# A change to a kernel

A Trainium2 kernel in raw Bass. Each change is traced through the code before it is run; then its result is given, and at the end why.

## The inputs

The reference program's inputs, by name, type and shape:

~~~text
x: float32 [32, 64, 128]
ctx_1024: float32 [32, 1601, 128]
mask_BxSxS2_bf1: bool [32, 64, 1601]
L0_xattn_Wq: float32 [128, 128]
L0_xattn_bq: float32 [128]
L0_xattn_Wk: float32 [128, 128]
L0_xattn_bk: float32 [128]
L0_xattn_Wv: float32 [128, 128]
L0_xattn_bv: float32 [128]
L0_xattn_Wo: float32 [128, 128]
L0_xattn_bo: float32 [128]
L0_attn_Wq: float32 [128, 128]
L0_attn_bq: float32 [128]
L0_attn_Wk: float32 [2, 128, 128]
L0_attn_bk: float32 [2, 128]
L0_attn_Wv: float32 [2, 128, 128]
L0_attn_bv: float32 [2, 128]
L0_attn_Wo: float32 [128, 128]
L0_attn_bo: float32 [128]
L0_attn_ln_g: float32 [128]
L0_attn_ln_b: float32 [128]
L0_ffn_gate_w: float32 [8, 128]
L0_ffn_expert_bias: float32 [8]
L0_ffn_w_up: float32 [8, 512, 128]
L0_ffn_w_down: float32 [8, 128, 512]
~~~

## The kernel

This version passes the check below. Parts that the changes do not touch are left out, as marked.

~~~python
from contextlib import ExitStack
import concourse.bass as bass
from concourse import mybir
F32 = mybir.dt.float32
BF16 = mybir.dt.bfloat16
U8 = mybir.dt.uint8
U16 = mybir.dt.uint16
I32 = mybir.dt.int32
ALU = mybir.AluOpType
ACT = mybir.ActivationFunctionType
AX = mybir.AxisListType
P = 128
NB, SQ, SK, D = 32, 64, 1601, 128
NH = 16
DH = D // NH
NPAIR = NH // 2
TOK = NB * SQ
NT = TOK // P
# ... lines 19 to 24 left out
M_SLICE = slice(49, 85, 7)
# ... lines 26 to 37 left out
E, I = 8, 512
# ... lines 39 to 44 left out
LATE_WEIGHTS = [
    ("x_bv", [P, 1], False), ("x_wo", [P, D], False), ("x_bo", [P, D], True),
    ("w5", [P, 5 * D], False), ("b5", [P, 5 * D], True), ("blocks", [P, D], False),
    ("ln_g", [P, 1], False), ("ln_b", [P, 1], False), ("a_wo", [P, D], False), ("a_bo", [P, D], True),
# ... lines 49 to 52 left out
class QueryPhase:
    def __init__(self, nc, ctx, drams, keep, room):
        self.nc, self.d, self.keep, self.room = nc, drams, keep, room
        sb = lambda n, s, d: ctx.enter_context(nc.sbuf_tensor(n, s, d))
        sem = lambda n: ctx.enter_context(nc.semaphore(n))
        self.wq, self.bq, self.bqs = sb("wq", [P, D], F32), sb("bq", [P, 1], F32), sb("bqs", [P, 1], F32)
        self.stats, self.mv = sb("stats", [P, NT, 6], F32), sb("mv", [P, NT, 2], F32)
        self.eps_t, self.expo, self.rstd = sb("eps_t", [P, NT], F32), sb("expo", [P, NT], F32), sb("rstd", [P, NT], F32)
# ... lines 61 to 70 left out
        self.fmin_done, self.fsum_done, self.ok_done, self.okm_done, self.flag_done, self.cst = (
            sem("fmin_done"), sem("fsum_done"), sem("ok_done"), sem("okm_done"), sem("flag_done"), sem("cst"))
# ... lines 73 to 77 left out
    def load_x(self, sp):
# ... lines 79 to 84 left out
        sp.dma_start(x_sb[:, 4:NT, :], xv[:, 4:NT, :]).then_inc(self.x_in[1], 16)
# ... lines 86 to 94 left out
    def gpsimd(self, pool, meanwhile):
        nc = self.nc
        pool.memset(self.keep["ones_f"][:, :], 1.0).then_inc(self.cst, 1)
        pool.memset(self.eps_t[:, :], EPS).then_inc(self.cst, 1)
        pool.memset(self.expo[:, :], -0.5).then_inc(self.cst, 1)
        pool.wait_ge(self.cst, 3)
        for n, (t0, t1) in enumerate(((0, 4), (4, NT))):
            meanwhile(n)
            pool.wait_ge(self.var_done, t1)
            nc.gpsimd.tensor_tensor(self.rstd[:, t0:t1], self.mv[:, t0:t1, 1], self.eps_t[:, t0:t1], ALU.add)\
                .then_inc(self.cst, 1)
            pool.wait_ge(self.cst, 4 + n)
            nc.gpsimd.tensor_tensor(self.rstd[:, t0:t1], self.rstd[:, t0:t1], self.expo[:, t0:t1], ALU.pow)\
                .then_inc(self.rstd_done, 1)
    def vector(self, dve):
        nc, x_sb, xn = self.nc, self.keep["x_sb"], self.room["xn"]
        for n, (t0, t1) in enumerate(((0, 4), (4, NT))):
# ... lines 112 to 118 left out
        nc.vector.tensor_scalar(self.bqs[:, :], self.bq[:, :], DH ** -0.5, None, ALU.mult).then_inc(self.bqs_done, 1)
        nc.vector.tensor_copy(self.keep["ident_b"][:, :], self.keep["ident"][:, :]).then_inc(self.identb_done, 1)
        for n, (t0, t1) in enumerate(((0, 4), (4, NT))):
            dve.wait_ge(self.rstd_done, n + 1)
            for t in range(t0, t1):
                nc.vector.tensor_scalar(xn[:, t * D:(t + 1) * D], x_sb[:, t, :], self.mv[:, t, 0:1],
                                        self.rstd[:, t:t + 1], ALU.subtract, ALU.mult).then_inc(self.xn_done, 1)
        qf, rest = self.room["qf"], self.rest
        for g in range(4):
            s = slice(512 * g, 512 * g + 512)
# ... lines 129 to 141 left out
    def check_mask(self, dve):
# ... lines 143 to 147 left out
        nc.vector.scalar_tensor_tensor(out=self.ok_b[:, :], in0=self.fsum[:, :], scalar=257.0 * self.piece,
                                       in1=self.ok_a[:, :], op0=ALU.is_equal, op1=ALU.mult).then_inc(self.ok_done, 1)
# ... lines 150 to 173 left out
    def tensor(self, pe, g):
# ... lines 175 to 180 left out
        for t in range(4 * g, 4 * g + 4):
            last = nc.tensor.transpose(ps_t[g % 2][:, (t % 4) * P:(t % 4 + 1) * P], xn[:, t * D:(t + 1) * D],
# ... lines 183 to 189 left out
    def count_true(self, pe):
        pe.wait_ge(self.ok_done, 3)
        pe.wait_ge(self.cst, 1)
# ... lines 193 to 202 left out
LOADS = {-47: "ctx", -28: "k_write", -26: "k_read", -5: "m_rows"}
# ... lines 204 to 224 left out
        if b is not None and (kind, b, n) not in PRIMED:
# ... lines 226 to 240 left out
def cross_attention(nc, keep, drams, w, late_in):
# ... lines 242 to 244 left out
    with ExitStack() as ctx:
        sb = lambda n, s, d: ctx.enter_context(nc.sbuf_tensor(n, s, d))
        psb = lambda n: ctx.enter_context(nc.psum_tensor(n, [P, 512], F32))
        sem = lambda n: ctx.enter_context(nc.semaphore(n))
        wk, wv, bk = sb("wk", [P, D], F32), sb("wv", [P, D], F32), sb("bk", [P, 1], F32)
# ... lines 250 to 279 left out
        score = ctx.enter_context(nc.psum_tensor("score", [P, 2, 512], F32))
        maxps = [ctx.enter_context(nc.psum_tensor(f"maxps{i}", [P, 2, 512], F32)) for i in range(2)]
        pvps, misc = psb("pvps"), psb("misc")
        query = QueryPhase(nc, ctx, drams, keep, {
# ... lines 284 to 290 left out
        cst, ones_in, xb_done = sem("cst1"), [sem(f"ones_in{i}") for i in range(NB3)], sem("xb_done")
# ... lines 292 to 294 left out
        v_done, v_evac = sem("v_done"), sem("v_evac")
# ... lines 296 to 328 left out
        def rows_of(j):
            return slice(ROW0 + j, ROW0 + j + 15 * ROW_STEP + 1, ROW_STEP)
# ... lines 331 to 335 left out
        def sync_program(sp):
# ... lines 337 to 384 left out
            with sp.If(query.all_true(sp)):
# ... lines 386 to 388 left out
                for pos in range(FIRST, LAST):
# ... lines 390 to 393 left out
                    for off, what in LOADS.items():
                        b = batch_at(pos, off)
                        if b is None or (b < 2 and what in ("k_write", "k_read")) or (what == "ctx" and b < NB3):
                            continue
                        if what == "ctx":
                            sp.wait_ge(v_done, (b - NB3 + 1) * 4)
# ... lines 400 to 410 left out
            with sp.Else():
                def body(b, r, half, known):
                    if known != 0:
                        sp.wait_ge(v_done, b * 4)
# ... lines 415 to 436 left out
        def pool_program(pool):
# ... lines 438 to 492 left out
            for t in range(NT):
                last = nc.gpsimd.tensor_tensor(keep["x_sb"][:, t, :], keep["x_sb"][:, t, :], w["x_bo"][:, :], ALU.add)
            last.then_inc(xb_done, 1)
            pool.wait_ge(xb_done, 1)
            for g in range(NE):
                pool.wait_ge(e_var, 4 * g + 4)
                mine = slice(4 * g, 4 * g + 4)
                nc.gpsimd.tensor_tensor(query.rstd[:, mine], query.mv[:, mine, 1], query.eps_t[:, mine], ALU.add)\
# ... lines 501 to 504 left out
        def scalar_program(act):
# ... lines 506 to 521 left out
            def early(kind, g):
                if kind == "att":
                    if g == 0:
                        act.wait_ge(late_in, LATE)
                        act.wait_ge(v_done, NB * 4)
# ... lines 527 to 589 left out
        def vector_program(dve):
# ... lines 591 to 595 left out
            def split_m(b, first):
# ... lines 597 to 605 left out
                nc.vector.tensor_scalar(at(0), heads(mx), -1.0, None, ALU.mult).then_inc(m_chain, 1)
                dve.wait_ge(m_chain, b * 4 + 2)
                nc.vector.scalar_tensor_tensor(out=heads(mrest), in0=heads(mx), scalar=-1.0, in1=at(0),
                                               op0=ALU.mult, op1=ALU.subtract).then_inc(m_chain, 1)
# ... lines 610 to 613 left out
            def evac_v(b, g, p, used):
                t0, t1 = VG[g]
                n = keys_of(t1 - 1)
                dve.wait_ge(v_done, b * 4 + (g + 1))
# ... lines 618 to 626 left out
            def norm_o(b, r, p):
# ... lines 628 to 631 left out
                for a in range(2):
                    dst = att[64 * p:64 * p + 64, bass.ds(r * D, D)].rearrange("q (p a d) -> q p a d", a=2, d=DH)
                    nc.vector.tensor_tensor(
                        dst[:, :, a, :], back[64 * a:64 * a + 64, :, a * DH:(a + 1) * DH],
                        rec[64 * a:64 * a + 64, :].unsqueeze(2).to_broadcast([64, NPAIR, DH]),
                        ALU.mult).then_inc(att_done, 1)
            def early(kind, g):
                if kind == "sum":
                    if g == 0:
                        dve.wait_ge(xb_done, 1)
                        dve.wait_ge(v_done, NB * 4)
                    dve.wait_ge(e_wo_ps, g + 1)
                    nc.vector.tensor_tensor(x_sb[:, 4 * g:4 * g + 4, :], e_wo_bank.rearrange("p (t d) -> p t d", d=D),
                                            x_sb[:, 4 * g:4 * g + 4, :], ALU.add).then_inc(e_sum, 1)
# ... lines 646 to 651 left out
                else:
                    dve.wait_ge(e_rstd, g + 1)
                    for t in e_tiles(g):
                        last = nc.vector.tensor_scalar(ctxT[1][:, t * P:(t + 1) * P], x_sb[:, t, :],
                                                       query.mv[:, t, 0:1], query.rstd[:, t:t + 1],
                                                       ALU.subtract, ALU.mult)
                    last.then_inc(e_xn, 1)
            nc.vector.memset(tiny[:, :], 1e-9).then_inc(cst, 1)
# ... lines 660 to 665 left out
            last.then_inc(cst, 1)
# ... lines 667 to 685 left out
            with dve.Else():
                def body(b, r, half, known):
# ... lines 688 to 708 left out
                    for t in range(KT):
                        n = keys_of(t)
                        for h in range(2):
                            at = lambda a: a[0:n, :].rearrange("k (h q) -> k h q", q=SQ)
                            hs = slice(h * 512, h * 512 + 512)
# ... lines 714 to 730 left out
        def tensor_program(pe):
# ... lines 732 to 737 left out
            def v_proj(b, g, buf):
# ... lines 739 to 743 left out
                last.then_inc(v_done, 1)
            def max_step(b, s, buf, queries, first):
# ... lines 746 to 751 left out
                for a in range(2):
                    rows = slice(64 * a, 64 * a + 64)
                    for side in range(2):
                        pair = 2 * quad + side
                        last = nc.tensor.matmul(maxps[s % 2][64 * side:64 * side + 64, a, 0:w], queries[rows, pair, :],
                                                kst[buf][rows, pair, lo:lo + w], start=True, stop=True)
# ... lines 758 to 764 left out
            def scores(b, t, buf, queries, into=score):
                n = keys_of(t)
                for pair in range(NPAIR):
                    for a in range(2):
                        rows = slice(64 * a, 64 * a + 64)
                        last = nc.tensor.matmul(into[0:n, a, pair * SQ:(pair + 1) * SQ],
                                                kst[buf][rows, pair, t * P:t * P + n], queries[rows, pair, :],
# ... lines 772 to 839 left out
            with pe.If(query.all_true(pe)):
# ... lines 841 to 870 left out
                def value_tile(tile):
                    if 0 <= tile < TILES:
                        b, t = divmod(tile, KT)
                        p_v(b, t, b % 2, tile % NPR, b == 0)
                pe.wait_ge(cst, 2)
                for pos in range(FIRST, LAST):
                    for tile in SCORES_AT.get(pos, (pos,)):
                        score_tile(tile)
                    for tile in values_at(pos):
                        value_tile(tile)
                    other(pos)
                    maxima(pos)
                    for kind, g in EARLY_PE.get(pos, ()):
                        early(kind, g)
            with pe.Else():
                def body(b, r, half, known):
                    prev = ("v", 0, 1) if known == 0 else ("o", b - 1, 0)
                    work = [("k", j) for j in range(NCH)] + [("v", g) for g in range(4)]
                    if known == 1:
                        pe.wait_ge(ctx_in[0], 32)
                    for kind, n in work[NCH + 2:] if known == 0 else work[NCH:] if known == 1 else work:
                        evacuated(pe, *prev)
                        if kind == "k":
                            k_proj(b, b, n, 0)
                        else:
                            v_proj(b, n, 0)
                        prev = (kind, b, n)
                    pe.wait_ge(cst, 2)
                    keys_in(pe, b)
                    pe.wait_ge(qe_in, b * 96 + 96)
                    pe.wait_ge(m_zeroed, b * 16 + 16)
                    if not isinstance(b, int):
                        pe.sem_inc(max_begun, 1)
                    for s in range(16):
                        max_step(b, s, 0, qe, known == 0)
                    evacuated(pe, *prev)
                    m_rows(b)
                    evacuated(pe, "m", b, 0)
                    for h in range(2):
                        if h:
                            pe.wait_ge(fill_evac, b * 2 + 1)
                        nc.tensor.matmul(misc[:, :], m_ones[:, h, :], mrows[:, :, :], start=True, stop=True)\
                            .then_inc(fill_done, 1)
                    pe.wait_ge(m_in, b * 16 + 16)
                    for t in range(KT):
                        if not (known == 0 and t == 0):
                            pe.wait_ge(exp_done, b * KT + t)
                        scores(b, t, 0, qe)
                        p_v(b, t, 0, t % 2, known == 0)
                    pe.wait_ge(fill_evac, b * 2 + 2)
                    o_back(b)
                pe.wait_ge(sel_done, 4)
                batches(pe, body)
                for pos in EARLY_PE:
                    for kind, g in EARLY_PE[pos]:
                        early(kind, g)
        block = ctx.enter_context(nc.Block())
        @block.sync
        def _(sp):
            sync_program(sp)
        @block.gpsimd
        def _(pool):
            pool_program(pool)
        @block.scalar
        def _(act):
            scalar_program(act)
        @block.vector
        def _(dve):
            vector_program(dve)
        @block.tensor
        def _(pe):
            tensor_program(pe)
def self_attention(nc, w, keep, load_expert):
    (x_sb, att, xnT, xn1, xn3T, logit, ident, late_in) = keep
    NG, GT = 4, 4
    QK, VV = 3 * D, 2 * D
    G8 = QK // DH
    with ExitStack() as ctx:
        sb = lambda n, s: ctx.enter_context(nc.sbuf_tensor(n, s, F32))
        psb = lambda n: ctx.enter_context(nc.psum_tensor(n, [P, 512], F32))
# ... lines 951 to 957 stand in the diff
        state = sb("state", [P, NT, 2 * D])
        qT = sb("qT", [P, TOK])
        on, onT = xn1, attT
        stats, mv = sb("stats1", [P, 3, NT, 6]), sb("mv1", [P, 3, NT, 2])
        rstd, epsv, minus_half = sb("rstd1", [P, 3, NT]), sb("epsv", [P, GT]), sb("minus_half", [P, GT])
        wsum = sb("wsum", [P, 5 * D])
        psT = [psb(f"psT{i}") for i in range(2)]
        psM = [psb(f"psM{i}") for i in range(2)]
        psQ, psV = psb("psQ"), psb("psV")
        psG = [psb(f"psG{i}") for i in range(2)]
        t_done, t_evac = sem("t_done"), sem("t_evac")
        m_done, m_evac = sem("m_done"), sem("m_evac")
        p_done, y_done, v_copied, v_done = sem("p_done"), sem("y_done"), sem("v_copied"), sem("vv_done")
        stat_done, var_done, rstd_done = sem("stat1"), sem("var1"), sem("rstd1_done")
        eps_add = sem("eps_add")
        n_done, cst, x1b_done, wsum_done = sem("n_done"), sem("cst2"), sem("x1b_done"), sem("wsum_done")
        th_done, w_done, sq_done, ss_done, root_done, nrm_add, inv_done, k_ready = (
            sem("th_done"), sem("w_done"), sem("sq_done"), sem("ss_done"), sem("root_done"), sem("nrm_add"),
            sem("inv_done"), sem("k_ready"))
        g_done, st1, state_done = sem("g_done"), sem("st1"), sem("state_done")
        gate_done, logit_done = sem("gate_done"), sem("logit_done")
        block = ctx.enter_context(nc.Block())
        q_of = lambda t: (psQ, psG[0])[t % 2]
        v_of = lambda t: (psV, psG[1])[t % 2]
        g_of = lambda t: (psG[0], psG[1], psQ, psV)[t % 4]
        o_of = lambda g: (psM[0], psM[1], psG[0], psG[1])[g]
        cols = lambda t: slice(t * P, (t + 1) * P)
        tiles = lambda g: range(GT * g, GT * g + GT)
        grp = lambda g: slice(GT * g, GT * g + GT)
        nth = lambda rnd, g: 0 if rnd == 0 else 1 + (rnd - 1) * NG + g
        T_Q, T_ON, T_X3 = 2, 2 + NG, 2 + 2 * NG
        @block.sync
        def _(sp):
            for p in range(2):
                load_expert(sp, p, p)
        @block.gpsimd
# ... lines 994 to 1002 stand in the diff
                    pool.wait_ge(var_done, (n + 1) * GT)
                    nc.gpsimd.tensor_tensor(rstd[:, rnd, grp(g)], mv[:, rnd, grp(g), 1], epsv[:, :], ALU.add)\
                        .then_inc(eps_add, 1)
                    pool.wait_ge(eps_add, n + 1)
                    nc.gpsimd.tensor_tensor(rstd[:, rnd, grp(g)], rstd[:, rnd, grp(g)], minus_half[:, :], ALU.pow)\
                        .then_inc(rstd_done, 1)
            rstds(0)
# ... lines 1010 to 1021 stand in the diff
                    last = nc.gpsimd.tensor_tensor(x_sb[:, t, :], x_sb[:, t, :], w["a_bo"][:, :], ALU.add)
                last.then_inc(x1b_done, 1)
            rstds(1)
            rstds(2)
        @block.scalar
        def _(act):
            act.wait_ge(late_in, LATE)
            def out_of_psT(n, dst, scale=None, bias=None):
                act.wait_ge(t_done, n + 1)
                if bias is None:
                    nc.scalar.activation(dst, psT[n % 2][:, :], ACT.Copy).then_inc(t_evac, 1)
                elif scale is None:
                    nc.scalar.activation(dst, psT[n % 2][:, :], ACT.Identity, bias=bias).then_inc(t_evac, 1)
                else:
                    nc.scalar.activation(dst, psT[n % 2][:, :], ACT.Identity, bias=bias, scale=scale).then_inc(t_evac, 1)
            part = lambda a, g: a[:, 512 * g:512 * g + 512]
            out_of_psT(0, part(attT, NG - 1), bias=w["x_bv"][:, 0:1])
            def square(g):
                act.wait_ge(w_done, g + 1)
                if g >= 2:
                    act.wait_ge(ss_done, g - 1)
                nc.scalar.activation(sq[:, g % 2, :, :], y[:, grp(g), :], ACT.Square, bias=1.0).then_inc(sq_done, 1)
            for g in range(NG):
# ... lines 1045 to 1051 stand in the diff
                if g:
                    square(g - 1)
                if g == 1:
                    out_of_psT(1, part(xnT, NG - 1))
            square(NG - 1)
            for g in range(NG):
                act.wait_ge(ss_done, g + 1)
                nc.scalar.activation(nrm[:, grp(g), :], ss[:, grp(g), :], ACT.Sqrt).then_inc(root_done, 1)
            for g in range(NG):
                out_of_psT(T_Q + g, part(qT, g))
            for g in range(NG):
                out_of_psT(T_ON + g, part(onT, g), scale=w["ln_g"][:, 0:1], bias=w["ln_b"][:, 0:1])
            for g in range(NG):
                out_of_psT(T_X3 + g, part(xn3T, g))
        @block.vector
        def _(dve):
            dve.wait_ge(late_in, LATE)
            for j in range(5):
                last = nc.vector.tensor_tensor(wsum[:, cols(j)], w["w5"][:, cols(j)], ident[:, :], ALU.add)
            last.then_inc(wsum_done, 1)
            def statistics(rnd, g, src):
                n = nth(rnd, g)
                for t in tiles(g):
                    nc.vector.bn_stats(stats[:, rnd, t, :], src(t)).then_inc(stat_done, 1)
                dve.wait_ge(stat_done, (n + 1) * GT)
                for t in tiles(g):
                    nc.vector.bn_aggr(mv[:, rnd, t, :], stats[:, rnd, t, :]).then_inc(var_done, 1)
            def normalise(rnd, g, src, dst):
                n = nth(rnd, g)
                dve.wait_ge(rstd_done, n + 1)
                for t in tiles(g):
                    last = nc.vector.tensor_scalar(dst[:, t, :], src(t), mv[:, rnd, t, 0:1], rstd[:, rnd, t:t + 1],
                                                   ALU.subtract, ALU.mult)
                last.then_inc(n_done, 1)
            dve.wait_ge(m_done, 1)
            nc.vector.tensor_tensor(x_sb[:, grp(NG - 1), :], psM[1][:, :].rearrange("p (t d) -> p t d", d=D),
                                    x_sb[:, grp(NG - 1), :], ALU.add).then_inc(m_evac, 1)
            dve.wait_ge(m_evac, 1)
            statistics(0, NG - 1, lambda t: x_sb[:, t, :])
            def biases(g):
                for t in tiles(g):
                    dve.wait_ge(p_done, t + 1)
                    nc.vector.tensor_tensor(y[:, t, :], q_of(t)[:, 0:QK], w["b5"][:, 0:QK], ALU.add).then_inc(y_done, 1)
            def silu(g):
                dve.wait_ge(th_done, g + 1)
                nc.vector.scalar_tensor_tensor(out=y[:, grp(g), :], in0=th[:, grp(g), :], scalar=1.0,
                                               in1=y[:, grp(g), :], op0=ALU.add, op1=ALU.mult).then_inc(w_done, 1)
            def sum_squares(g):
                dve.wait_ge(sq_done, g + 1)
                nc.vector.tensor_reduce(ss[:, grp(g), :].rearrange("p t h -> p (t h)"),
                                        sq[:, g % 2, :, :].rearrange("p t (h d) -> p (t h) d", d=DH), AX.X, ALU.add)\
                    .then_inc(ss_done, 1)
            for g in range(NG + 2):
                if g < NG:
                    biases(g)
                if g == 0:
                    normalise(0, NG - 1, lambda t: x_sb[:, t, :], xn1)
                if 1 <= g < NG + 1:
                    silu(g - 1)
                if g >= 2:
                    sum_squares(g - 2)
            for g in range(NG):
                dve.wait_ge(root_done, g + 1)
                flat = nrm[:, grp(g), :].rearrange("p t h -> p (t h)")
                nc.vector.tensor_scalar(flat, flat, 2e-6, None, ALU.add).then_inc(nrm_add, 1)
            def invert(g):
                dve.wait_ge(nrm_add, g + 1)
                flat = nrm[:, grp(g), :].rearrange("p t h -> p (t h)")
                nc.vector.reciprocal(flat, flat).then_inc(inv_done, 1)
            def by_norms(g):
                dve.wait_ge(inv_done, g + 1)
                heads = y[:, grp(g), :].rearrange("p t (h d) -> p (t h) d", d=DH)
                flat = nrm[:, grp(g), :].rearrange("p t h -> p (t h)")
                nc.vector.scalar_tensor_tensor(
                    out=heads, in0=heads, scalar=1.0, in1=flat.unsqueeze(2).to_broadcast([P, GT * G8, DH]),
                    op0=ALU.add, op1=ALU.mult).then_inc(k_ready, 1)
            def states(g):
                for t in tiles(g):
                    dve.wait_ge(g_done, t + 1)
                    if t >= 2:
                        dve.wait_ge(state_done, t - 1)
                    nc.vector.tensor_tensor(
                        st[:, t % 2, :].rearrange("p (b d) -> p b d", b=2),
                        g_of(t)[:, 0:2 * D].rearrange("p (b d) -> p b d", b=2),
                        w["blocks"][:, :].unsqueeze(1).to_broadcast([P, 2, D]), ALU.mult).then_inc(st1, 1)
                    dve.wait_ge(st1, t + 1)
                    nc.vector.tensor_tensor(state[:, t, :], g_of(t)[:, 2 * D:4 * D], st[:, t % 2, :], ALU.mult)\
                        .then_inc(state_done, 1)
            invert(0)
            for g in range(NG + 1):
                if g + 1 < NG:
                    invert(g + 1)
                if g < NG:
                    by_norms(g)
                if g:
                    states(g - 1)
            for g in range(NG):
                dve.wait_ge(m_done, 1 + g + 1)
                statistics(1, g, lambda t: o_of(g)[:, cols(t % GT)])
                if g:
                    normalise(1, g - 1, lambda t: o_of(g - 1)[:, cols(t % GT)], on)
            normalise(1, NG - 1, lambda t: o_of(NG - 1)[:, cols(t % GT)], on)
            dve.wait_ge(t_done, T_X3)
            for g in range(NG):
                dve.wait_ge(m_done, 1 + NG + g + 1)
                dve.wait_ge(x1b_done, g + 1)
                nc.vector.tensor_tensor(x_sb[:, grp(g), :], psM[g % 2][:, :].rearrange("p (t d) -> p t d", d=D),
                                        x_sb[:, grp(g), :], ALU.add).then_inc(m_evac, 1)
                dve.wait_ge(m_evac, 1 + g + 1)
                statistics(2, g, lambda t: x_sb[:, t, :])
                if g:
                    normalise(2, g - 1, lambda t: x_sb[:, t, :], on)
            normalise(2, NG - 1, lambda t: x_sb[:, t, :], on)
            dve.wait_ge(gate_done, NG)
            nc.vector.tensor_tensor(
                logit[:, :, :], psQ[:, 0:NT * E].rearrange("p (t e) -> p t e", e=E),
                w["ebias"][:, :].unsqueeze(1).to_broadcast([P, NT, E]), ALU.add).then_inc(logit_done, 1)
            dve.wait_ge(logit_done, 1)
        @block.tensor
        def _(pe):
            pe.wait_ge(late_in, LATE)
            def into_psT(n, src, g):
                if n >= 2:
                    pe.wait_ge(t_evac, n - 1)
                for t in tiles(g):
                    last = nc.tensor.transpose(psT[n % 2][:, cols(t % GT)], src(t), ident[:, :])
                last.then_inc(t_done, 1)
            def into_psM(read_out, lhsT, rhs, g, ready):
                if g >= 2:
                    pe.wait_ge(m_evac, read_out + g - 1)
                pe.wait_ge(t_evac, ready)
                for t in tiles(g):
                    last = nc.tensor.matmul(psM[g % 2][:, cols(t % GT)], lhsT[:, cols(t)], rhs, start=True, stop=True)
                last.then_inc(m_done, 1)
            def project(t):
                if t >= 2:
                    pe.wait_ge(y_done, t - 1)
                nc.tensor.matmul(q_of(t)[:, 0:QK], xnT[:, cols(t)], wsum[:, 0:QK], start=True, stop=True)
                if t >= 2:
                    pe.wait_ge(v_copied, t - 1)
                nc.tensor.matmul(v_of(t)[:, 0:VV], xnT[:, cols(t)], wsum[:, QK:QK + VV], start=True, stop=True)\
                    .then_inc(p_done, 1)
            into_psT(0, lambda t: att[:, cols(t)], NG - 1)
            pe.wait_ge(wsum_done, 1)
            for t in range(2):
                project(t)
            pe.wait_ge(t_evac, 1)
            for t in tiles(NG - 1):
                last = nc.tensor.matmul(psM[1][:, cols(t % GT)], attT[:, cols(t)], w["x_wo"][:, :], start=True, stop=True)
            last.then_inc(m_done, 1)
            for t in range(2, 2 * GT):
                project(t)
            pe.wait_ge(n_done, 1)
            into_psT(1, lambda t: xn1[:, t, :], NG - 1)
            for t in range(2 * GT, NT):
                if t == 3 * GT:
                    pe.wait_ge(t_evac, 2)
                project(t)
            for g in range(NG):
# ... lines 1211 to 1222 stand in the diff
                pe.wait_ge(state_done, min(NT, GT * (g + 1) + 2))
                if g < 2:
                    pe.wait_ge(m_evac, 1)
                for t in tiles(g):
                    for b in range(2):
                        last = nc.tensor.matmul(o_of(g)[64 * b:64 * b + 64, cols(t % GT)],
                                                qT[:, t * P + 64 * b:t * P + 64 * b + 64], state[:, t, b * D:(b + 1) * D],
                                                start=True, stop=True)
                last.then_inc(m_done, 1)
            for g in range(NG):
                pe.wait_ge(n_done, 1 + g + 1)
                into_psT(T_ON + g, lambda t: on[:, t, :], g)
            for g in range(NG):
                into_psM(1, onT, w["a_wo"][:, :], g, T_ON + g + 1)
            def gate(g):
                pe.wait_ge(t_evac, T_X3 + g + 1)
                pe.wait_ge(state_done, NT)
                for t in tiles(g):
                    last = nc.tensor.matmul(psQ[:, t * E:(t + 1) * E], xn3T[:, cols(t)], w["gate"][:, :],
                                            start=True, stop=True)
                last.then_inc(gate_done, 1)
            for g in range(NG):
                pe.wait_ge(n_done, 1 + NG + g + 1)
                into_psT(T_X3 + g, lambda t: on[:, t, :], g)
                if g:
                    gate(g - 1)
            gate(NG - 1)
def experts(nc, keep, load_expert, out_d):
    (x_sb, xn3, xn3T, logit, before, wup, wdn, up_in) = keep
    TB = TOK // 512
    with ExitStack() as ctx:
        sb = lambda n, s: ctx.enter_context(nc.sbuf_tensor(n, s, F32))
        psb = lambda n: ctx.enter_context(nc.psum_tensor(n, [P, 512], F32))
        sem = lambda n: ctx.enter_context(nc.semaphore(n))
        hT = [sb(f"hT{i}", [P, IC, 512]) for i in range(2)]
        acc = sb("acc", [P, NT, D])
        ex, pr = sb("ex", [P, NT, E]), sb("pr", [P, NT, E])
        top, tot, rtot = sb("top", [P, NT]), sb("tot", [P, NT]), sb("rtot", [P, NT])
        above, ties, rank = sb("above", [P, NT, E, E]), sb("ties", [P, NT, E, E]), sb("rank", [P, NT, E])
        kept, tot2, sw = sb("kept", [P, NT, E]), sb("tot2", [P, NT]), sb("sw", [P, NT * E])
        swe = [sb(f"swe{i}", [P, NT]) for i in range(2)]
        stats, mv = sb("stats3", [P, NT, 6]), sb("mv3", [P, NT, 2])
        rstd, epsv, minus_half = sb("rstd3", [P, NT]), sb("epsv3", [P, 4]), sb("minus_half3", [P, 4])
        ps_up = [psb(f"ps_up{i}") for i in range(4)]
        ps_dn = [psb(f"ps_dn{i}") for i in range(2)]
        exp_done, chain, swe_done = sem("gexp_done"), sem("gate_chain"), sem("swe_done")
        up_done, gelu_done, dn_done, acc_done = sem("up_done"), sem("gelu_done"), sem("dn_done"), sem("acc_done")
        acc_zero, res_done = sem("acc_zero"), sem("res_done")
        sub_done, cst, eps_add, rstd_done = sem("sub_done"), sem("cst3"), sem("eps_add3"), sem("rstd3_done")
        stat_done, var_done, n_done, y_done, stored = sem("stat3"), sem("var3"), sem("n3"), sem("y3"), sem("stored")
        block = ctx.enter_context(nc.Block())
        def pairs(eng, body, last_apart=False):
            for p in range(2):
                body(p, 0, p, p)
            with eng.Fori(1, E // 2 - last_apart) as r:
                for p in range(2):
                    body(r * 2 + p, r, p, None)
            if last_apart:
                for p in range(2):
                    body(E - 2 + p, E // 2 - 1, p, E - 2 + p)
        @block.sync
        def _(sp):
            def body(e, r, p, known):
                if known is None:
                    sp.wait_ge(dn_done, e * TB - TB)
                    load_expert(sp, e, p)
            pairs(sp, body)
            out_v = out_d.rearrange("(t p) d -> p t d", p=P)
            for g in range(4):
                sp.wait_ge(y_done, g + 1)
                sp.dma_start(out_v[:, 4 * g:4 * g + 4, :], acc[:, 4 * g:4 * g + 4, :]).then_inc(stored, 16)
            sp.wait_ge(stored, 64)
        @block.scalar
        def _(act):
            act.wait_ge(sub_done, 1)
            nc.scalar.activation(ex[:, :, :], logit[:, :, :], ACT.Exp).then_inc(exp_done, 1)
            def body(e, r, p, known):
                for tb in range(TB):
                    for c in range(IC):
                        act.wait_ge(up_done, e * (TB * IC) + (tb * IC + c + 1))
# ... lines 1303 to 1307 left out
        def _(pool):
            nc.gpsimd.tensor_tensor(x_sb[:, :, :], x_sb[:, :, :], xn3[:, :, :], ALU.add).then_inc(res_done, 1)
            pool.memset(epsv[:, :], EPS).then_inc(cst, 1)
            pool.memset(minus_half[:, :], -0.5).then_inc(cst, 1)
            pool.wait_ge(cst, 2)
            for g in range(4):
                pool.wait_ge(var_done, 4 * (g + 1))
                s = slice(4 * g, 4 * g + 4)
                nc.gpsimd.tensor_tensor(rstd[:, s], mv[:, s, 1], epsv[:, :], ALU.add).then_inc(eps_add, 1)
# ... lines 1317 to 1319 left out
        def _(dve):
# ... lines 1321 to 1325 left out
            by_e = lambda a: a[:, :].unsqueeze(2).to_broadcast([P, NT, E])
# ... lines 1327 to 1330 left out
            then_wait(nc.vector.tensor_reduce(tot[:, :], ex[:, :, :], AX.X, ALU.add))
            then_wait(nc.vector.reciprocal(rtot[:, :], tot[:, :]))
            then_wait(nc.vector.tensor_tensor(pr[:, :, :], ex[:, :, :], by_e(rtot), ALU.mult))
            of_j = pr[:, :, :].unsqueeze(2).to_broadcast([P, NT, E, E])
            of_e = pr[:, :, :].unsqueeze(3).to_broadcast([P, NT, E, E])
            nc.vector.tensor_tensor(above[:, :, :, :], of_j, of_e, ALU.is_gt)
            then_wait(nc.vector.tensor_tensor(ties[:, :, :, :], of_j, of_e, ALU.is_equal))
            then_wait(nc.vector.tensor_tensor(ties[:, :, :, :].rearrange("p t e j -> p t (e j)"),
                                              ties[:, :, :, :].rearrange("p t e j -> p t (e j)"),
                                              before[:, :].unsqueeze(1).to_broadcast([P, NT, E * E]), ALU.mult))
            then_wait(nc.vector.tensor_tensor(above[:, :, :, :], above[:, :, :, :], ties[:, :, :, :], ALU.add))
            then_wait(nc.vector.tensor_reduce(rank[:, :, :], above[:, :, :, :], AX.X, ALU.add))
            then_wait(nc.vector.scalar_tensor_tensor(out=kept[:, :, :], in0=rank[:, :, :], scalar=2.0,
                                                     in1=pr[:, :, :], op0=ALU.is_lt, op1=ALU.mult))
            then_wait(nc.vector.tensor_reduce(tot2[:, :], kept[:, :, :], AX.X, ALU.add))
            then_wait(nc.vector.tensor_scalar(tot2[:, :], tot2[:, :], 1e-6, None, ALU.add))
            then_wait(nc.vector.reciprocal(tot2[:, :], tot2[:, :]))
            then_wait(nc.vector.tensor_tensor(sw[:, :].rearrange("p (e t) -> p t e", e=E), kept[:, :, :],
                                              by_e(tot2), ALU.mult))
            dve.wait_ge(acc_zero, 1)
            def body(e, r, p, known):
                if not (known is not None and known < 2):
                    dve.wait_ge(acc_done, e * TB - TB)
                nc.vector.tensor_copy(swe[p][:, :], sw[:, bass.ds(e * NT, NT)]).then_inc(swe_done, 1)
                dve.wait_ge(swe_done, e + 1)
                for tb in range(TB):
# ... lines 1357 to 1359 left out
                    for j in range(4):
                        t = 4 * tb + j
                        last = nc.vector.scalar_tensor_tensor(
                            out=acc[:, t, :], in0=ps_dn[tb % 2][:, j * P:(j + 1) * P], scalar=swe[p][:, t:t + 1],
                            in1=acc[:, t, :], op0=ALU.mult, op1=ALU.add)
# ... lines 1365 to 1374 left out
            def finish(g):
                dve.wait_ge(rstd_done, g + 1)
                for t in range(4 * g, 4 * g + 4):
                    last = nc.vector.tensor_scalar(acc[:, t, :], acc[:, t, :], mv[:, t, 0:1], rstd[:, t:t + 1],
                                                   ALU.subtract, ALU.mult)
                last.then_inc(n_done, 1)
                dve.wait_ge(n_done, g + 1)
                s = slice(4 * g, 4 * g + 4)
                dve.wait_ge(res_done, 1)
                nc.vector.tensor_tensor(acc[:, s, :], acc[:, s, :], x_sb[:, s, :], ALU.add).then_inc(y_done, 1)
# ... lines 1385 to 1412 left out
def build(nc, a, out_d):
    with ExitStack() as ctx:
        sb = lambda n, s, d: ctx.enter_context(nc.sbuf_tensor(n, s, d))
        x_sb = sb("x_sb", [P, NT, D], F32)
        ident = sb("ident", [P, P], F32)
        att = sb("att", [P, NT * D], F32)
# ... lines 1419 to 1425 left out
        late_in = ctx.enter_context(nc.semaphore("late_in"))
# ... lines 1427 to 1429 left out
        xn1 = sb("xn1", [P, NT, D], F32)
        logit = sb("logit", [P, NT, E], F32)
        wup = [sb(f"wup{i}", [P, I], F32) for i in range(2)]
        wdn = [sb(f"wdn{i}", [P, IC, D], F32) for i in range(2)]
        up_in = [ctx.enter_context(nc.semaphore(f"up_in{i}")) for i in range(2)]
# ... lines 1435 to 1439 left out
def kernel(**inputs):
# ... lines 1441 to 1445 left out
    by_pair = lambda w: w.reshape(NPAIR, 2, DH, -1).transpose(1, 2, 0, 3).reshape(D, -1)
    row, col = (lambda v: v.reshape(1, -1)), (lambda v: v.reshape(-1, 1))
    wk, bk, wv, bv = (n["L0_attn_" + s] for s in ("Wk", "bk", "Wv", "bv"))
    host = {
        "x": n["x"].reshape(TOK, D),
# ... lines 1451 to 1459 left out
        "b5": row(np.concatenate([n["L0_attn_bq"], bk[0], bk[1], bv[0], bv[1]])),
# ... lines 1461 to 1473 left out
    out = nc.dram_tensor("out", (TOK, D), F32, kind="ExternalOutput").ap()
    build(nc, aps, out)
    r = run_bass_kernel_spmd(nc, [arrays], core_ids=[0])
    return r.results[0]["out"].reshape(NB, SQ, D)
~~~

## The check

Each version is built for the chip and then run in the instruction-level simulator with its race detector on. The run must end, and the outputs must be finite and agree with the reference within bounds. A version can fail by a data race, a semaphore race, a deadlock, NaN or inf, wrong values, a read of memory that it has not written, or a refusal by the build. The simulator fills memory that was never written with NaN and refuses most reads of bytes that still belong to an earlier tile. The race detector takes semaphore waits and drains, with what follows from them, as order. Queue order serves between TensorE's matmuls and transposes, except in the row-tile case below; on another engine it does not order a compute instruction's write after an earlier compute instruction's read, whatever the distance. It also counts as data races, when nothing orders them, two engines on one PSUM bank and 32-partition quadrant, reads included; two matmuls from different row tiles of one tiling mode into one bank and quadrant; and two Pool instructions in which different Q7 cores both read or both write the same 16 partitions, the cores being counted from each operand's start partition. A wait on an engine's compute instruction covers its earlier compute instructions. Most reads of SBUF or PSUM bytes last written under another tensor's name are refused, padding included.

## Change 1, to the kernel above

~~~diff
--- before.py
+++ after.py
@@ -951,7 +951,7 @@
         sem = lambda n: ctx.enter_context(nc.semaphore(n))
         attT = sb("attT", [P, TOK])
         y, v_raw = sb("y", [P, NT, QK]), [sb(f"v_raw{i}", [P, VV]) for i in range(4)]
-        vv = sb("vv", [P, NT, 2, 2, D])
+        vv = sb("vv", [P, NT, 2, D])
         th, sq = sb("th", [P, NT, QK]), sb("sq", [P, 2, GT, QK])
         ss, nrm = sb("ss", [P, NT, G8]), sb("nrm", [P, NT, G8])
         st = sb("st", [P, 2, 2 * D])
@@ -994,9 +994,8 @@
         def _(pool):
             pool.memset(epsv[:, :], EPS).then_inc(cst, 1)
             pool.memset(minus_half[:, :], -0.5).then_inc(cst, 1)
-            pool.memset(vv[:, :, :, :, :].rearrange("p t k b d -> p (t k b d)"), 0.0).then_inc(cst, 1)
             pool.wait_ge(late_in, LATE)
-            pool.wait_ge(cst, 3)
+            pool.wait_ge(cst, 2)
             def rstds(rnd):
                 for g in range(NG) if rnd else (NG - 1,):
                     n = nth(rnd, g)
@@ -1010,12 +1009,10 @@
             pool.wait_ge(rstd_done, 1)
             for t in range(NT):
                 pool.wait_ge(v_copied, t + 1)
-                for b in range(2):
-                    rows = slice(64 * b, 64 * b + 64)
-                    nc.gpsimd.tensor_tensor(
-                        vv[rows, t, :, b, :], v_raw[t % 4][rows, :].rearrange("p (k d) -> p k d", k=2),
-                        w["b5"][rows, QK:QK + VV].rearrange("p (k d) -> p k d", k=2), ALU.add).then_inc(v_done, 1)
-            pool.wait_ge(v_done, 2 * NT)
+                nc.gpsimd.tensor_tensor(
+                    vv[:, t, :, :], v_raw[t % 4][:, :].rearrange("p (k d) -> p k d", k=2),
+                    w["b5"][:, QK:QK + VV].rearrange("p (k d) -> p k d", k=2), ALU.add).then_inc(v_done, 1)
+            pool.wait_ge(v_done, NT)
             pool.wait_ge(n_done, 1)
             for g in range(NG):
                 for t in tiles(g):
@@ -1045,7 +1042,7 @@
                 for t in tiles(g):
                     act.wait_ge(p_done, t + 1)
                     if t >= 4:
-                        act.wait_ge(v_done, 2 * t - 6)
+                        act.wait_ge(v_done, t - 3)
                     nc.scalar.activation(v_raw[t % 4][:, :], v_of(t)[:, 0:VV], ACT.Copy).then_inc(v_copied, 1)
                 act.wait_ge(y_done, (g + 1) * GT)
                 nc.scalar.activation(th[:, grp(g), :], y[:, grp(g), :], ACT.Tanh, scale=0.5).then_inc(th_done, 1)
@@ -1211,12 +1208,15 @@
                 pe.wait_ge(k_ready, g + 1)
                 into_psT(T_Q + g, lambda t: y[:, t, 0:D], g)
                 for t in tiles(g):
-                    pe.wait_ge(v_done, 2 * t + 2)
+                    pe.wait_ge(v_done, t + 1)
                     if t >= 4:
                         pe.wait_ge(state_done, t - 3)
                     for k in range(2):
-                        last = nc.tensor.matmul(g_of(t)[:, k * 2 * D:(k + 1) * 2 * D], y[:, t, (1 + k) * D:(2 + k) * D],
-                                                vv[:, t, k, :, :].rearrange("p b d -> p (b d)"), start=True, stop=True)
+                        for b in range(2):
+                            rows = slice(64 * b, 64 * b + 64)
+                            last = nc.tensor.matmul(g_of(t)[:, (2 * k + b) * D:(2 * k + b + 1) * D],
+                                                    y[rows, t, (1 + k) * D:(2 + k) * D], vv[rows, t, k, :],
+                                                    start=True, stop=True)
                     last.then_inc(g_done, 1)
             for g in range(NG):
                 pe.wait_ge(t_evac, T_Q + g + 1)
~~~

### Trace

1. The hunks in order.
 - Hunk 1: SBUF tensor `vv` goes from `[P, NT, 2, 2, D]` to `[P, NT, 2, D]`; the block index b is dropped.
 - Hunk 2: Pool no longer memsets `vv`; the wait on `cst` goes from 3 to 2.
 - Hunk 3: Pool's two half-partition adds per tile become one 128-partition add; the final `v_done` wait goes from `2 * NT` to `NT`.
 - Hunk 4: ScalarE's reuse guard for `v_raw` goes from `2 * t - 6` to `t - 3`.
 - Hunk 5: TensorE's wait goes from `2 * t + 2` to `t + 1`. Two K=128, N=256 matmuls per tile become four K=64, N=128 matmuls into `g_of(t)`, with `rows` 0:64 and 64:128.

2. Hunk 1, size and indices. Per partition `vv` was 16*2*2*128*4 = 32768 bytes and is now 16384. The total shrinks, so no space sum is needed. The printed users of `vv` are the Pool add, `vv[:, t, :, :]`, shape [128, 2, 128], and the matmul operand `vv[rows, t, k, :]`, shape [64, 128]. Both match the new rank.

3. Hunk 2. Does the count still match? `cst` is incremented by `epsv` and `minus_half`, making 2, and `pool.wait_ge(cst, 2)` needs both. Was the memset needed by a byte still read? It supplied the zero off-diagonal blocks. For each t the new add writes all 128 partitions, both k and all 128 columns, which is the whole tile slice, so after t = 15 every byte of `vv` is written. Nothing unwritten remains for the matmul to read. Closed.

4. Hunk 3, operand and engine. The add reads `v_raw[t % 4]` (SBUF, 256 columns as 2 x 128) and `w["b5"][:, QK:QK + VV]`, columns 384 to 640 of 640, as 2 x 128. The output is SBUF. All three shapes are [128, 2, 128], and no operand is in PSUM, which Pool could not reach. Consecutive adds write different t slices from partition 0, so core ranges line up and bytes do not overlap. Each add increments `v_done` by 1, so the count after tile t is t + 1 and the last is 16 = `NT`. The wait on `NT` is met by all the adds.

5. Hunk 4, slot reuse. For t = 4 ScalarE rewrites `v_raw[0]` after `v_done >= 1`, which is the add of tile 0, the last reader of slot 0. For t = 9 slot 1 needs `v_done >= 6`, the add of tile 5. For t = 15 slot 3 needs `v_done >= 12`, the add of tile 11. Each is exactly the reader of the previous occupant. Could this deadlock? The add of tile 0 waits for `v_copied >= 1`, which the activation of tile 0 gives without a guard. The chain moves forward. Closed by `act.wait_ge(v_done, t - 3)`.

6. Hunk 5, the wait. For t = 0 TensorE needs `v_done >= 1`, for t = 7 it needs 8, for t = 15 it needs 16. Each equals the count after the add of that tile, which now covers both halves of the partitions. `k_ready >= g + 1` precedes it for `y`. The increment `last.then_inc(g_done, 1)` stands after both loops, so `g_done` still rises by 1 per tile, and VectorE's `dve.wait_ge(g_done, t + 1)` matches.

7. Hunk 5, arithmetic. Before, column block (k, b) of the output was the sum over 128 rows of y times `vv[.., k, b, :]`, with zeros outside rows 64b to 64b+63. Now column block `(2 * k + b) * D` is the sum over exactly those 64 rows. For k=0, b=0 the columns are 0:128; k=0, b=1 gives 128:256; k=1, b=0 gives 256:384; k=1, b=1 gives 384:512. `states` reads `[:, 0:2 * D]` and `[:, 2 * D:4 * D]` as two b blocks each, so the layout is preserved. Every matmul has `start=True, stop=True`; does a later start damage an earlier block? The Trainium skill's PSUM page says starting a group clears only written-bits over the bank and leaves data, and nothing accumulates here afterwards. The values are right as mathematics.

8. Hunk 5, operand legality. Both inputs start at partition 0 for b=0 and at partition 64 for b=1, and the lengths are 64. These are aligned row tile positions, and `scores` already forms `rows = slice(64 * a, 64 * a + 64)` with the same kind of operand. The output is [128, 128] fp32, starting at partition 0, within one 2 KiB bank. There is no evidence of a refusal.

9. Hunk 5, banks. Question: do the b=0 and b=1 matmuls, now in different row tiles, share a PSUM bank and quadrant? `psb` gives `[P, 512]` F32, 2048 bytes per partition, so one whole bank. `g_of = lambda t: (psG[0], psG[1], psQ, psV)[t % 4]` picks one bank per tile.
 - For t=0, all four matmuls write `psG[0]`, partitions 0:128, quadrants 0 to 3. Row tiles alternate: rows 0:64, 64:128, 0:64, 64:128.
 - For t=6 the same happens in `psQ`; for t=15 in `psV`.
 Disjoint columns do not help, since the collision is by bank and quadrant.

10. Is there an order between them? Inside the k and b loops there is no `wait_ge`; the only increment is on the last matmul. Queue order is all that separates b=0 from b=1, and the check does not take that as order across row tiles. The Trainium skill's PSUM page states that different row tiles may not access one bank at the same time and that software must synchronise them, with measured collision errors for wide outputs. Both use the same 64-row, 128-column mode.

11. Contrast with the other row-tiled code. `scores` writes `into[0:n, a, ...]` of `[P, 2, 512]`, where a selects both the row tile and the bank. `max_step` likewise uses `maxps[s % 2][..., a, 0:w]`. There each row tile has its own bank. The new code has b choose columns within one bank, so that separation is absent. The suspicion does not close.

12. Remaining places. Against other engines, the bank reuse guard `pe.wait_ge(state_done, t - 3)` for t >= 4 is unchanged: at t=4 it needs 1, VectorE's last read of `psG[0]`. For t < 4 the use of `psQ` and `psV` follows the projections, whose readers finish before `k_ready` (through `y_done` and the norm chain) or `v_done` (through `v_copied`). For t=3 the wait is `v_done >= 4`, but `psV` was last read by the ScalarE copy of tile 14; `into_psT(T_Q + 0)` and `k_ready` for group 0 come after VectorE's full `root_done` loop to 4, hence after ScalarE's earlier `square(NG - 1)`, hence after all its copies. Closed by `dve.wait_ge(root_done, g + 1)` run for every g before `invert` and `by_norms`.

13. Weighing. Counts, coverage, sizes, layout and values hold. The unordered pair of matmuls from row tiles 0 and 64 into one bank and the same four quadrants is present at t=0, on every schedule. No earlier failure appears in the changed lines. The forecast is a data race of the PSUM bank kind, met at the first tile's k=0, b=0 and b=1 matmuls into `psG[0]`.

Verdict before the run: it fails with a data race (chance of passing: 4 in 100).

### Result

The version failed with a data race.

~~~text
PsumBankConflict: PSUM bank conflict (core 0): PE WRITE(psG0) and the earlier PE WRITE(psG0) both use PSUM bank 6, partitions 0-31, and nothing orders them: the earlier instruction is PE instruction #12874 and engine PE is only synchronized with PE instructions through #12869. PSUM collision: two Tensor Engine matmuls from different row tiles (stationary operands at SBUF partitions 0 and 64, tiling mode 64x128) write the same PSUM bank quadrant (partitions 0-127 and 0-127) without ordering. The PE array runs different row tiles of one tiling mode concurrently; on trn2 this is NRT error 1004 (PSUM_COLLISION) at 4 or more fp32 columns per matmul and silently wrong sums at 1-2 columns.
Prior Instruction I-25809 :  PE Matmult wait:S[vv_done]>=1 out=[dt.float32@psG0_set:[[512, 128], [1, 128]]] in=[dt.float32@vv_set:[[4096, 64], [1, 128]], dt.float32@y_set+128:[[6144, 64], [1, 128]]] start_tensor_calc=True stop_tensor_calc=True tile_size=(64, 128) tile_position=(0, 0) 
Current Instruction I-25810 :  PE Matmult out=[dt.float32@psG0_set+128:[[512, 128], [1, 128]]] in=[dt.float32@vv_set+262144:[[4096, 64], [1, 128]], dt.float32@y_set+393344:[[6144, 64], [1, 128]]] start_tensor_calc=True stop_tensor_calc=True tile_size=(64, 128) tile_position=(64, 0) 
~~~

## Trying a fix

Steps 9 and 10 of the trace found it: I-25809 at tile position (0, 0) and I-25810 at (64, 0), both tile size (64, 128), write `psG0`, bank 6, with no wait between. A repair can order the two b halves; separate banks would also mean splitting VectorE's reads in `states`.

~~~diff
--- before.py
+++ after.py
@@ -976,4 +976,5 @@
             sem("inv_done"), sem("k_ready"))
         g_done, st1, state_done = sem("g_done"), sem("st1"), sem("state_done")
+        g_half = sem("g_half")
         gate_done, logit_done = sem("gate_done"), sem("logit_done")
         block = ctx.enter_context(nc.Block())
@@ -1212,7 +1213,10 @@
                     if t >= 4:
                         pe.wait_ge(state_done, t - 3)
-                    for k in range(2):
-                        for b in range(2):
-                            rows = slice(64 * b, 64 * b + 64)
+                    for b in range(2):
+                        rows = slice(64 * b, 64 * b + 64)
+                        if b:
+                            last.then_inc(g_half, 1)
+                            pe.wait_ge(g_half, t + 1)
+                        for k in range(2):
                             last = nc.tensor.matmul(g_of(t)[:, (2 * k + b) * D:(2 * k + b + 1) * D],
                                                     y[rows, t, (1 + k) * D:(2 + k) * D], vv[rows, t, k, :],
~~~

Both k matmuls of rows 0:64 now run first; the second raises `g_half` to t + 1, and TensorE waits for that before rows 64:128 enter the bank. The next tile uses another bank, and `state_done` still guards reuse four tiles later. `g_done` keeps one increment per tile, so VectorE's count stands. The new semaphore is raised again only after the wait, so it cannot race. The remaining risks are one more semaphore and a second fault hidden by the first. Chance of passing: 91 in 100.

The patched version passed the check.

The run confirms the order that `g_half` gives, the new loop order and the unchanged `g_done` count; the patched version was not run on a chip. It cures the fault and keeps the smaller `vv` and the single Pool add, but gives up overlap of the two row tiles within one `t`. "separate banks would also mean splitting VectorE's reads" is false: in a two-bank tensor such as `score`, one access pattern spans both banks.

## Why change 1 failed

The rule comes from the Trainium skill's PSUM page and the message: different row tiles of one tiling mode may not write the same bank and quadrant unordered. Before the change each matmul used all 128 partitions of its inputs, so there was a single row tile and one bank per tile was safe.

A chip would be harmed: the message gives error 1004 at 4 or more fp32 columns, and each matmul here writes 128.

The trace in hindsight. The forecast was right. Steps 9 and 10 decided it, and step 11 set it against `scores` and `max_step`, where a picks both row tile and bank. The message confirms the pair forecast in step 13. The passing run of the patched version bears out the counts of steps 3 to 6 and the operand legality of step 8, whose wording had left a refusal open. No deciding line was left out.

To carry over. When a full-height matmul is split into matmuls on different partition halves of its inputs, check that no two row tiles write the same PSUM bank and quadrant, or that a semaphore wait or an explicit drain stands between them, since disjoint columns of one bank and TensorE queue order do not separate them. If banks are then shared between iterations, recount the read and reuse waits.
